# A change to a kernel

A Trainium2 kernel in raw Bass. Each change is traced through the code before it is run; then its result is given, and at the end why.

## The inputs

From the reference program:

~~~python
kernel_name = 'mk_seq_preln_d1_jaxref_r8_412ad1'
_drawn_inputs = setup_inputs
def setup_inputs(seed: int=0):
    np.random.seed(seed)
    _w = jnp.asarray
    def _L0_attn_setup():
        import jax, jax.numpy as jnp
        import numpy as np
        HIDDEN = 256
        N_HEADS = 16
        HEAD_DIM = HIDDEN // N_HEADS
        def rotate_half(x):
            x1, x2 = jnp.split(x, 2, axis=-1)
            return jnp.concatenate([-x2, x1], axis=-1)
        key = jax.random.key(seed)
        k0, k1, k2, k3, k4 = jax.random.split(key, 5)
        B, S = (1, 256)
        scale = 1.0 / np.sqrt(HIDDEN)
        return {'hidden_states': jax.random.normal(k0, (B, S, HIDDEN), dtype=jnp.float32), 'Wq': jax.random.normal(k1, (HIDDEN, HIDDEN), dtype=jnp.float32) * scale, 'Wk': jax.random.normal(k2, (HIDDEN, HIDDEN), dtype=jnp.float32) * scale, 'Wv': jax.random.normal(k3, (HIDDEN, HIDDEN), dtype=jnp.float32) * scale, 'Wo': jax.random.normal(k4, (HIDDEN, HIDDEN), dtype=jnp.float32) * scale, 'gate': jnp.zeros((1, N_HEADS, 1, 1), dtype=jnp.float32)}
    _L0_attn_in = _L0_attn_setup()
    def _L0_ffn_setup():
        import jax, jax.numpy as jnp
        import numpy as np
        B, S, H, F, E, K = (2, 128, 256, 688, 8, 2)
        key = jax.random.key(seed)
        k0, k1, k2, k3, k4 = jax.random.split(key, 5)
        x = jax.random.normal(k0, (B, S, H), dtype=jnp.float32)
        router_w = jax.random.normal(k1, (E, H), dtype=jnp.float32) * 0.02
        gate_w = jax.random.normal(k2, (E, F, H), dtype=jnp.float32) * 0.02
        up_w = jax.random.normal(k3, (E, F, H), dtype=jnp.float32) * 0.02
        down_w = jax.random.normal(k4, (E, H, F), dtype=jnp.float32) * 0.02
        return {'x': x, 'router_w': router_w, 'gate_w': gate_w, 'up_w': up_w, 'down_w': down_w}
    _L0_ffn_in = _L0_ffn_setup()
    _d = {'L0_attn_hidden_states': _L0_attn_in['hidden_states'], 'L0_attn_Wq': _L0_attn_in['Wq'], 'L0_attn_Wk': _L0_attn_in['Wk'], 'L0_attn_Wv': _L0_attn_in['Wv'], 'L0_attn_Wo': _L0_attn_in['Wo'], 'L0_attn_gate': _L0_attn_in['gate'], 'L0_ffn_router_w': _L0_ffn_in['router_w'], 'L0_ffn_gate_w': _L0_ffn_in['gate_w'], 'L0_ffn_up_w': _L0_ffn_in['up_w'], 'L0_ffn_down_w': _L0_ffn_in['down_w']}
    _x0 = _d['L0_attn_hidden_states']
    _d['L0_attn_hidden_states'] = jax.random.normal(jax.random.fold_in(jax.random.key(seed), 1), (1, 1024, 256), dtype=_x0.dtype)
    del _x0
    return _d
def setup_inputs(seed=0):
    import zlib
    import numpy as np
    out = dict(_drawn_inputs(seed))
    spreads = {'L0_attn_gate': (0.0, 0.8)}
    factors = {'L0_ffn_router_w': 3.276,
     'L0_ffn_gate_w': 2.879,
     'L0_ffn_up_w': 2.855,
     'L0_ffn_down_w': 2.86}
    for name, (base, spread) in spreads.items():
        noise = np.random.default_rng([zlib.crc32(name.encode()), seed]).standard_normal(out[name].shape)
        drawn = base * np.exp(spread * noise) if base else spread * noise
        out[name] = jnp.asarray(drawn.astype(out[name].dtype))
    for name, factor in factors.items():
        out[name] = (out[name] * factor).astype(out[name].dtype)
    return out
~~~

## The kernel

This version passes the check below. Parts that the changes do not touch are left out, as marked.

~~~python
from contextlib import ExitStack
import concourse.bass as bass
from concourse import mybir
from concourse.alu_op_type import AluOpType as ALU
import numpy as np
ACT = mybir.ActivationFunctionType
F32, BF16, U32, I32 = mybir.dt.float32, mybir.dt.bfloat16, mybir.dt.uint32, mybir.dt.int32
AX = mybir.AxisListType
P = 128
T, H, NH = 1024, 256, 16
HD = H // NH
TT, HB = T // P, H // P
HALF = T // 2
E, F, K = 8, 688, 2
FB = [P, P, P, P, 88, 88]
FO = [sum(FB[:i]) for i in range(len(FB))]
FN = F // 2
NTILE = (K * T + E * (P - 1)) // P
PAIRS = (NTILE - 1) // 2
NSLOT = (E * T) + P
ROW = H + 2
EPS = 1e-5
NQ = NH // 4
UNITS = 2 * NQ
STEPS = 32
GROUPS = 6
QPART = [0, 0, 1, 1, 0, 2]
KPART = [0, 1, 0, 1, 2, 0]
SROWS = GROUPS * HD
LEAD = 44
PEEL = 11
C_ID, C_MASK, C_TRI, C_LTI, C_J, C_IOTA = 0, 128, 256, 384, 448, 512
C_EVEN = C_IOTA + E
C_ROW0 = C_EVEN + PAIRS
C_PAD = C_ROW0 + NTILE + 1
C_TOK = C_PAD + 1
C_LIST = C_TOK + TT
C_TAU = C_LIST + E
NCONST = C_TAU + (NTILE + 1) * E
def constants():
# ... lines 41 to 47 left out
    c[:, C_J:C_J + E * E] = np.tile(np.arange(T // P) * P, E)
# ... lines 49 to 58 left out
def block_kernel(nc, x_d, w_d, rope_d, const_d, gate_d, router_d, gu_d, dn_d, out_d):
    ctx = ExitStack()
    with ctx:
        WORDS = 53200
        mem = ctx.enter_context(nc.sbuf_tensor("mem", [P, WORDS], F32))
        psum = ctx.enter_context(nc.psum_tensor("psum", [P, 8, 512], F32))
        def words(at, *shape, dt=F32, parts=P):
            n = int(np.prod(shape))
            v = mem[0:parts, at:at + (n if dt != BF16 else n // 2)]
            if dt != F32:
                v = v.bitcast(dt)
            names = "abcd"[:len(shape)]
            if len(shape) > 1:
                v = v.rearrange(f"p ({' '.join(names)}) -> p {' '.join(names)}",
                                **dict(zip(names, shape)))
            return v
        G = 0
        gu = words(G, E, HB, 2 * F)
        xn = words(G, TT, H)
        kfeat_tok = words(G, TT, H)
# ... lines 79 to 92 left out
        A = E * HB * 2 * F
# ... lines 94 to 99 left out
        def keep(*shape, dt=F32, parts=P):
            n = int(np.prod(shape))
            n = n if dt != BF16 else (n + 1) // 2
            v = words(at[0], *shape, dt=dt, parts=parts)
            at[0] += n
            return v
# ... lines 106 to 113 left out
        const = keep(NCONST)
        xn2 = keep(4, K, ROW)
        ident_b = keep(P, dt=BF16)
        state = keep(HB, P + 8)
# ... lines 118 to 170 left out
        hidT = keep(2, len(FB), P)
        xg = keep(2, ROW)
        xgT = keep(2, HB, P)
        yt = keep(2, H)
        assert at[0] <= b_end, at[0] - b_end
        ident = const[:, C_ID:C_ID + P]
        parts_d = nc.dram_tensor("parts_d", [2, 3, H, T], BF16).ap()
        xg_d = nc.dram_tensor("xg_d", [NSLOT, ROW], F32).ap()
        sum_d = nc.dram_tensor("sum_d", [T + P, H], F32).ap()
        def sem(name):
            return ctx.enter_context(nc.semaphore(name))
        x_in = [sem(f"x_in{i}") for i in range(4)]
        w_in = [sem(f"w_in{i}") for i in range(3)]
        rope_in, const_in, gate_in, wo_in, router_in = (sem(n) for n in
            ("rope_in", "const_in", "gate_in", "wo_in", "router_in"))
        ones_set, kst_set, xg_set, xg_filled = (sem(n) for n in ("ones_set", "kst_set", "xg_set", "xg_filled"))
        identb_ready = sem("identb_ready")
        dve_step = sem("dve_step")
# ... lines 189 to 192 left out
        part_out = [sem(f"part_out{i}") for i in range(4)]
        v_ps, v_ready = sem("v_ps"), sem("v_ready")
        neg_ready, relu_ready, nexp_ready, feat_ready = (sem(n) for n in
            ("neg_ready", "relu_ready", "nexp_ready", "feat_ready"))
        kft_ps, kft_ready, st_ps, st_ready, lin_ps, lin_read, lin_ready = (sem(n) for n in
            ("kft_ps", "kft_ready", "st_ps", "st_ready", "lin_ps", "lin_read", "lin_ready"))
        gexp_ready, gate_ready = sem("gexp_ready"), sem("gate_ready")
        k_in, q_in = sem("k_in"), sem("q_in")
        k0_in = sem("k0_in")
        sc_ps, max_ready, mhl_ready, mT_ps, mT_ready, mrow_in = (sem(n) for n in
            ("sc_ps", "max_ready", "mhl_ready", "mT_ps", "mT_ready", "mrow_in"))
        sct_ps, exp_ready, av_ps, osb_ready, v_staged = (sem(n) for n in
            ("sct_ps", "exp_ready", "av_ps", "osb_ready", "v_staged"))
        oT_ps, oT_read, mix_ready = sem("oT_ps"), sem("oT_read"), sem("mix_ready")
        combT_ps, combT_ready, wo_ps, x2_ready, xn2_ready, row_ready, xn2T_ps, xn2T_ready = (sem(n) for n in
# ... lines 208 to 210 left out
        sum_init, scattered = sem("sum_init"), sem("scattered")
        gu_in, dn_in = sem("gu_in"), sem("dn_in")
        xg_in = [sem("xg_in0"), sem("xg_in1")]
        xgT_ps, xgT_ready, gu_ps, silu_ready, hid_ready = (sem(n) for n in
# ... lines 215 to 218 left out
        QK_IDX = [(0, 0), (0, 1), (1, 0), (1, 1)]
        x_v = x_d.rearrange("o (n p) h -> p (o n) h", p=P)
        pv = parts_d.rearrange("w s (b p) t -> w s p b t", p=P)
        xg_rows = xg_d.rearrange("(n p) h -> n p h", p=P)
        banks = lambda i, n: psum[:, i:i + n, :].rearrange("p b c -> p (b c)")
        cols = lambda hf: slice(hf * HALF, (hf + 1) * HALF)
        ALL = STEPS * UNITS
        def attention(eng, steps):
            for t in range(PEEL):
                steps(0, t)
            with eng.Fori(0, NQ // 2) as i:
                for t in range(PEEL, 2 * STEPS + PEEL):
                    steps(i, t)
            for t in range(PEEL, NQ * STEPS):
                steps(NQ // 2, t)
        def bank(hf, idx):
            return idx if hf else 7
        POST = {NQ * STEPS + n: w for n, w in {
            13: ("combT", 0), 14: ("copy", 0), 15: ("combT", 1), 16: ("copy", 1),
            18: ("wo", 0), 19: ("add", 0), 27: ("wo", 1), 28: ("add", 1), 31: ("norm", 0),
            STEPS + 12: ("xn2T", 2), STEPS + 13: ("copy", 2), STEPS + 14: ("xn2T", 3),
            STEPS + 15: ("copy", 3), STEPS + 17: ("logits", 0), STEPS + 18: ("choose", 0),
            STEPS + 20: ("top", 0), STEPS + 28: ("rank", 0), STEPS + 29: ("place", 0)}.items()}
        def place(i, t):
            return 2 * i + t // STEPS, t % STEPS, 2 * STEPS * i + t
        block = ctx.enter_context(nc.Block())
        @block.sync
        def _(sp):
            for i in range(4):
                sp.dma_start(x[:, 2 * i:2 * i + 2, :], x_v[:, 2 * i:2 * i + 2, :]).then_inc(x_in[i], 16)
                if i == 1:
                    sp.dma_start(const, const_d).then_inc(const_in, 16)
            sp.dma_start(wqkv[:, 1], w_d[:, 1]).then_inc(w_in[1], 16)
            sp.dma_start(wo, w_d[:, 3]).then_inc(wo_in, 16)
            sp.dma_start(router, router_d).then_inc(router_in, 16)
            def parts_out(i):
                w, hf = QK_IDX[i]
                for s, ready in enumerate((hi_ready, mid_ready, lo_ready)):
                    sp.wait_ge(ready, i + 1)
                    sp.dma_start(pv[w, s][:, :, cols(hf)], parts[:, w, s, :, cols(hf)]).then_inc(part_out[i], 16)
            def k_stack(qd, done):
                for g in range(GROUPS):
                    src = parts_d[0, KPART[g]].rearrange("(q j r) t -> q r j t", j=4, r=HD)[qd]
                    sp.dma_start(kst[g * HD:(g + 1) * HD, qd], src).then_inc(done, 16)
            def q_stack(qd, hf, sl):
                for g in range(GROUPS):
                    src = parts_d[1, QPART[g]].rearrange("(q j r) t -> q r j t", j=4, r=HD)[qd]
                    sp.dma_start(qst[g * HD:(g + 1) * HD, sl], src[:, :, cols(hf)]).then_inc(q_in, 16)
            def max_rows(u, sl):
                sp.wait_ge(mT_ready, u + 1)
                for s in range(2):
                    dst = qst[SROWS + s:SROWS + s + 1, sl].rearrange("p j q -> p (j q)")
                    sp.dma_start(dst, mT[16 * s:16 * s + 16]).then_inc(mrow_in, 16)
            for i in range(3):
                parts_out(i)
            for i in range(2):
                sp.wait_ge(part_out[i], 48)
            k_stack(0, k0_in)
            sp.wait_ge(part_out[2], 48)
            q_stack(0, 0, 0)
            for qd in range(1, NQ):
                k_stack(qd, k_in)
                sp.wait_ge(q_in, 16 * GROUPS * qd)
                q_stack(qd, 0, qd)
            parts_out(3)
            sp.wait_ge(part_out[3], 48)
            max_rows(0, 0)
            max_rows(1, 1)
            with sp.Fori(1, NQ + 1) as u:
                sp.wait_ge(exp_ready, STEPS * u)
                sp.wait_ge(q_in, 16 * GROUPS * (u + 3))
                q_stack(u - 1, 1, (u + 3) % 4)
                max_rows(u + 1, (u + 1) % 4)
            max_rows(6, 2)
            max_rows(7, 3)
            for hf in range(2):
                sp.wait_ge(x2_ready, 2 * hf + 2)
                sp.dma_start(sum_d[hf * HALF:(hf + 1) * HALF].rearrange("(n p) h -> p n h", p=P),
                             x[:, 4 * hf:4 * hf + 4]).then_inc(sum_init, 16)
            sp.dma_start(sum_d[T:], x[:, 0]).then_inc(sum_init, 16)
            sp.wait_ge(scattered, 16 * K * TT)
            sp.wait_ge(expert_ready, 2)
            def load_xg(t, par):
                row = sp.value_load(row_i[0:1, bass.ts(t, 1)], min_val=0, max_val=E * T)
                sp.dma_start(xg[:, par], xg_d[bass.ds(row, P), :]).then_inc(xg_in[par], 16)
            load_xg(0, 0)
            load_xg(1, 1)
            pairs = sp.value_load(pairs_i[0:1, 0:1], min_val=1, max_val=PAIRS)
            with sp.Fori(0, PAIRS) as i:
                with sp.If_lt(sp.to_reg(i), pairs):
                    for r in (1, 2):
                        t = 2 * i + r
                        sp.wait_ge(xgT_ready, t)
                        load_xg(t + 1, (r + 1) % 2)
            sp.wait_ge(y_added, 32 * pairs + 16)
            sp.dma_start(out_d.rearrange("o (p n) h -> p (o n h)", p=P),
                         sum_d[0:T].rearrange("(p n) h -> p (n h)", p=P)).then_inc(out_done, 16)
            sp.wait_ge(out_done, 16)
        @block.gpsimd
        def _(pool):
            pool.memset(half_c, -0.5).then_inc(ones_set, 1)
            pool.memset(ones8, 1.0).then_inc(ones_set, 1)
            pool.memset(vst.rearrange("p a n j c -> p (a n j c)"), 1.0).then_inc(ones_set, 1)
            pool.wait_ge(ones_set, 3)
            def reciprocal_root(c, n):
                pool.wait_ge(var_ready, n)
                nc.gpsimd.tensor_tensor(rstd[:, c], rstd[:, c], half_c[:, c], ALU.pow).then_inc(rstd_ready, 1)
            for g in range(4):
                reciprocal_root(slice(2 * g, 2 * g + 2), g + 1)
            for i, (w, hf) in enumerate(QK_IDX):
                o, c = (kT, qT)[w], cols(hf)
                pool.wait_ge(rope_mul, i + 1)
                nc.gpsimd.tensor_tensor(o[:, 0, c], tmp[:, 0], tmp[:, 1], ALU.subtract)
                nc.gpsimd.tensor_tensor(o[:, 1, c], tmp[:, 2], tmp[:, 3], ALU.add).then_inc(rope_ready, 1)
            tv = tmp.rearrange("p (b h) c -> p b (h c)", b=HB)
            for i, dst in enumerate((kfeat, qfeat)):
                pool.wait_ge(relu_ready, i + 1)
                pool.wait_ge(nexp_ready, i + 1)
                if i == 1:
                    pool.wait_ge(v_ps, 4)
                nc.gpsimd.tensor_tensor(dst, relu, tv, ALU.add).then_inc(feat_ready, 1)
            def stage_v(u, sl, qd):
                src = v.rearrange("p n (q c) -> p q n c", q=NQ)[:, qd].rearrange("p n (j c) -> p n j c", c=HD)
                nc.gpsimd.tensor_copy(vst[:, sl, :, :, 0:HD], src).then_inc(v_staged, 1)
            pool.wait_ge(v_ready, 4)
            stage_v(0, 0, 0)
            stage_v(1, 1, 1)
            pool.wait_ge(xg_set, 1)
            pool.wait_ge(k_in, 16 * GROUPS * (NQ - 1))
            pool.dma_start(xg_d.rearrange("(n p) h -> p n h", p=P),
                           xn2[:, 0, 0:1].to_broadcast([P, NSLOT // P, ROW])).then_inc(xg_filled, 16)
            pool.wait_ge(lin_ps, 5)
            for i in range(4):
                pool.wait_ge(part_out[i], 48)
            for e in range(E - 1):
                pool.dma_start(gu[:, e], gu_d[:, e]).then_inc(gu_in, 16)
            with pool.Fori(1, NQ - 1) as i:
                for r in range(2):
                    pool.wait_ge(v_ready, 4)
                    pool.wait_ge(av_ps, 16 * i + 8 * (r - 1))
                    stage_v(2 * i + r, r, (2 * i + r) % NQ)
            def scatter(hf):
                pool.wait_ge(slot_ready, hf + 1)
                for n in range(4):
                    for k in range(K):
                        pool.indirect_dma_start(
                            out=xg_d, out_offset=bass.IndirectOffsetOnAxis(ap=slot[:, hf, k, n:n + 1], axis=0),
                            in_=xn2[:, n, k], in_offset=None).then_inc(scattered, 16)
            reciprocal_root(slice(0, 4), 5)
            for u in (UNITS - 2, UNITS - 1):
                pool.wait_ge(av_ps, 8 * (u - 1))
                stage_v(u, u % 2, u % NQ)
            pool.wait_ge(xg_filled, 16)
            scatter(0)
            pool.wait_ge(sct_ps, ALL)
            for c, (o, n) in enumerate(zip(FO, FB)):
                pool.dma_start(dn[0:n, c], dn_d[o:o + n]).then_inc(dn_in, 16)
            reciprocal_root(slice(4, 8), 6)
            scatter(1)
            pool.dma_start(gu[:, E - 1], gu_d[:, E - 1]).then_inc(gu_in, 16)
            pool.wait_ge(sum_init, 48)
            def add_y(t, par):
                pool.wait_ge(y_ready, t + 1)
                pool.sem_inc(y_taken, 1)
                pool.indirect_dma_start(
                    out=sum_d, out_offset=bass.IndirectOffsetOnAxis(ap=meta_y[:, par, 1:2], axis=0),
                    in_=yt[:, par], in_offset=None, compute_op=ALU.add).then_inc(y_added, 16)
                pool.wait_ge(y_added, 16 * t + 16)
            pool.wait_ge(expert_ready, 2)
            pairs = pool.value_load(pairs_i[0:1, 0:1], min_val=1, max_val=PAIRS)
            with pool.Fori(0, PAIRS) as i:
                with pool.If_lt(pool.to_reg(i), pairs):
                    for r in (0, 1):
                        add_y(2 * i + r, r)
            add_y(2 * pairs, 0)
        @block.scalar
        def _(act):
            act.dma_start(wqkv[:, 0], w_d[:, 0]).then_inc(w_in[0], 16)
            act.dma_start(rope, rope_d).then_inc(rope_in, 16)
            act.dma_start(gate, gate_d.to_broadcast([P, NH])).then_inc(gate_in, 16)
            act.dma_start(wqkv[:, 2], w_d[:, 2]).then_inc(w_in[2], 16)
            act.wait_ge(gate_in, 16)
            nc.scalar.activation(gate_e, gate, ACT.Exp, scale=-1.0).then_inc(gexp_ready, 1)
            for hf in range(2):
                for b in range(HB):
                    act.wait_ge(xnT_ps, 2 * hf + b + 1)
                    nc.scalar.copy(xnT[:, b, cols(hf)], psum[:, 2 * hf + b]).then_inc(xnT_ready, 1)
            for i, (w, hf) in enumerate(QK_IDX):
                act.wait_ge(rope_ready, i + 1)
                nc.scalar.copy(parts[:, w, 0, :, cols(hf)], (kT, qT)[w][:, :, cols(hf)]).then_inc(hi_ready, 1)
                if i == 2:
                    act.wait_ge(v_ps, 2)
                    for j in range(2):
                        nc.scalar.copy(v[:, 2 * j:2 * j + 2], psum[:, j].rearrange("p (n c) -> p n c", n=2)).then_inc(v_ready, 1)
                act.wait_ge(res_ready, i + 1)
                nc.scalar.copy(parts[:, w, 1, :, cols(hf)], resid[:, i % 2]).then_inc(mid_ready, 1)
                if i == 2:
                    act.wait_ge(v_ps, 4)
                    for j in range(2, 4):
                        nc.scalar.copy(v[:, 2 * j:2 * j + 2], psum[:, j].rearrange("p (n c) -> p n c", n=2)).then_inc(v_ready, 1)
            for i in range(2):
                act.wait_ge(rope_mul, 4) if i == 0 else act.wait_ge(feat_ready, 1)
                nc.scalar.activation(relu, (kT, qT)[i], ACT.Relu).then_inc(relu_ready, 1)
                act.wait_ge(neg_ready, i + 1)
                nc.scalar.activation(tmp, tmp, ACT.Exp).then_inc(nexp_ready, 1)
            for i in range(4):
                b, g = i // 2, i % 2
                act.wait_ge(kft_ps, i + 1)
                nc.scalar.copy(kfeat_tok[:, 4 * g:4 * g + 4, b * P:(b + 1) * P],
                               psum[:, 4 + i].rearrange("p (n c) -> p n c", n=4)).then_inc(kft_ready, 1)
            def turned_copy(hf, n):
                if n < 2:
                    act.wait_ge(combT_ps, 2 * hf + n + 1)
                    nc.scalar.copy(combT[:, n], psum[:, bank(hf, n)]).then_inc(combT_ready, 1)
                else:
                    act.wait_ge(xn2T_ps, 2 * hf + n - 1)
                    nc.scalar.copy(xn2T[:, n - 2], psum[:, bank(hf, n + 2)]).then_inc(xn2T_ready, 1)
            def second_exp(hf):
                act.wait_ge(top_ready, hf + 1)
                nc.scalar.activation(pw_e, pw_d, ACT.Exp).then_inc(pexp_ready, 1)
            def osb_copy(u, par):
                act.wait_ge(av_ps, 8 * u + 8)
                nc.scalar.copy(osb[:, par], psum[:, 6]).then_inc(osb_ready, 1)
            def steps(i, t):
                u, r, n = place(i, t)
                if t % 4 == 0 and t >= 8:
                    act.wait_ge(av_ps, 16 * i + t // 4 - 1)
                act.wait_ge(sct_ps, n + 1)
                nc.scalar.activation(prob[:, t % 8], psum[:, 4 + t % 2], ACT.Exp,
                                     scale=HD ** -0.5).then_inc(exp_ready, 1)
                if r == 3 and t > 3:
                    osb_copy(u - 1, (t // STEPS - 1) % 2)
                if isinstance(n, int) and n in POST:
                    f, k = POST[n]
# ... lines 453 to 463 left out
            def silu(t, par):
                act.wait_ge(gu_ps, t + 1)
                nc.scalar.activation(act_g[:, par].rearrange("p (b c) -> p b c", b=2),
                                     psum[:, 0:2, 0:FN], ACT.Silu).then_inc(silu_ready, 1)
            def weigh(t, par):
                act.wait_ge(y_ps, t + 1)
                nc.scalar.activation(yt[:, par], psum[:, 6, 0:H], ACT.Copy,
                                     scale=meta_y[:, par, 0:1].bitcast(F32)).then_inc(y_ready, 1)
            act.wait_ge(expert_ready, 2)
            pairs = act.value_load(pairs_i[0:1, 0:1], min_val=1, max_val=PAIRS)
            silu(0, 0)
            with act.Fori(0, PAIRS) as i:
                with act.If_lt(act.to_reg(i), pairs):
                    for r in (1, 2):
                        t = 2 * i + r
# ... lines 479 to 484 left out
        def _(dve):
            V = nc.vector
            chain = [0]
            def link(ins):
                chain[0] += 1
                ins.then_inc(dve_step, 1)
                dve.wait_ge(dve_step, chain[0])
            def moments(lo, hi):
                for n in range(lo, hi):
                    ins = V.bn_stats(stat[:, n], x[:, n])
                link(ins)
                for n in range(lo, hi):
                    ins = V.bn_aggr(mv[:, n], stat[:, n])
                link(ins)
                V.tensor_scalar(rstd[:, lo:hi], mv[:, lo:hi, 1], EPS, None, ALU.add).then_inc(var_ready, 1)
            def normalise(i):
                dve.wait_ge(rstd_ready, i + 1)
                for n in (2 * i, 2 * i + 1):
                    V.tensor_scalar(xn[:, n], x[:, n], mv[:, n, 0:1], rstd[:, n:n + 1],
                                    ALU.subtract, ALU.mult).then_inc(xn_ready, 1)
# ... lines 505 to 515 left out
            V.memset(ones_b, 1.0)
            V.memset(xn2[:, 0, 0, 0:H + 1], 0.0)
            V.tensor_copy(xn2[:, 0, 0, H + 1:ROW].bitcast(U32), const[:, C_PAD:C_PAD + 1]).then_inc(xg_set, 1)
            dve.wait_ge(gexp_ready, 1)
            link(V.tensor_scalar(gate_1, gate_e, 1.0, None, ALU.add))
# ... lines 521 to 523 left out
            def split(i):
                w, hf = QK_IDX[i]
                dve.wait_ge(hi_ready, i + 1)
                V.tensor_tensor(resid[:, i % 2], (kT, qT)[w][:, :, cols(hf)], parts[:, w, 0, :, cols(hf)],
                                ALU.subtract).then_inc(res_ready, 1)
                dve.wait_ge(mid_ready, i + 1)
                V.tensor_tensor(parts[:, w, 2, :, cols(hf)], resid[:, i % 2], parts[:, w, 1, :, cols(hf)],
                                ALU.subtract).then_inc(lo_ready, 1)
# ... lines 532 to 543 left out
            def score_side(i, t):
                u, s, _ = place(i, t)
                par, k, pair = t // STEPS % 2, s // 2, STEPS * i + t // 2
                if s % 2:
                    dve.wait_ge(sc_ps, pair + 1)
                    V.tensor_reduce(mx[:, par, k:k + 1], banks(2 * (k % 2), 2), AX.X, ALU.max).then_inc(max_ready, 1)
                if s == STEPS - 1:
                    dve.wait_ge(max_ready, pair + 1)
                    V.tensor_copy(mhl[:, 0], mx[:, par]).then_inc(mhl_ready, 1)
# ... lines 553 to 556 left out
            def max_turned(u):
                dve.wait_ge(mT_ps, u + 1)
                dve.wait_ge(mrow_in, 32 * u)
                V.tensor_copy(mT, psum[0:32, 7, 0:P // 2].bitcast(BF16)).then_inc(mT_ready, 1)
            tv = tmp.rearrange("p (b h) c -> p b (h c)", b=HB)
            def minimum(i):
                dve.wait_ge(rope_ready, 4)
                if i == 1:
                    dve.wait_ge(feat_ready, 1)
                V.tensor_scalar(tv, (kT, qT)[i], 0.0, None, ALU.min).then_inc(neg_ready, 1)
            def mask_state():
                dve.wait_ge(st_ps, 1)
                for b in range(HB):
                    V.tensor_tensor(state[:, b, 0:P], psum[:, 4, b * P:(b + 1) * P],
                                    const[:, C_MASK:C_MASK + P], ALU.mult)
                    ins = V.tensor_tensor(state[:, b, P:], psum[:, 5, b * 8:(b + 1) * 8],
                                          const[:, C_MASK:C_MASK + P:HD], ALU.mult)
                ins.then_inc(st_ready, 1)
            def lin_norm():
                dve.wait_ge(lin_ps, 1)
                V.tensor_copy(lin_den.rearrange("p n b h -> p (n b h)"), psum[:, 7, 0:TT * NH]).then_inc(lin_read, 1)
                dve.wait_ge(lin_read, 1)
                link(V.reciprocal(lin_r, lin_den))
                link(V.tensor_tensor(lin_den, lin_r, gate.rearrange("p (b h) -> p b h", b=HB).unsqueeze(1)
                                     .to_broadcast([P, TT, HB, 8]), ALU.mult))
                for j in range(4):
                    dve.wait_ge(lin_ps, j + 2)
                    by = lin_den[:, 2 * j:2 * j + 2].rearrange("p n b h -> p (n b h)")
                    V.tensor_tensor(lin[:, 2 * j:2 * j + 2].rearrange("p n (h c) -> p (n h) c", c=HD),
                                    psum[:, 4 + j].rearrange("p (h c) -> p h c", c=HD),
                                    by.unsqueeze(2).to_broadcast([P, 2 * NH, HD]), ALU.mult).then_inc(lin_ready, 1)
            minimum(0)
            for s in range(LEAD):
                score_side(0, s)
                if s == 7:
                    minimum(1)
            mask_state()
            lin_norm()
            def mix(u, qd, hf):
                o = psum[:, 7].rearrange("p (b j c) -> p b j c", b=4, j=4)
                dve.wait_ge(oT_ps, u + 1)
                V.reciprocal(den_r, o[:, :, :, HD]).then_inc(oT_read, 1)
                dve.wait_ge(oT_read, 4 * u + 1)
                om = omg.rearrange("p (q j) -> p q j", q=NQ)[:, qd]
                V.tensor_tensor(den_g, den_r, om.unsqueeze(1).to_broadcast([P, 4, 4]), ALU.mult).then_inc(oT_read, 1)
                dve.wait_ge(oT_read, 4 * u + 2)
                dst = comb.rearrange("p n (q c) -> p q n c", q=NQ)[:, qd]
                V.tensor_tensor(dst.rearrange("p n (j c) -> p n j c", c=HD), o[:, :, :, 0:HD],
                                den_g.unsqueeze(3).to_broadcast([P, 4, 4, HD]), ALU.mult).then_inc(oT_read, 1)
                dve.wait_ge(oT_read, 4 * u + 3)
                src = lin[:, 4 * hf:4 * hf + 4].rearrange("p n (q c) -> p q n c", q=NQ)[:, qd]
                V.tensor_tensor(dst, dst, src, ALU.add).then_inc(oT_read, 1)
            def add_x(hf, n):
                dve.wait_ge(wo_ps, 2 * hf + n + 1)
                c = slice(4 * hf + 2 * n, 4 * hf + 2 * n + 2)
                V.tensor_tensor(x[:, c], x[:, c], psum[:, bank(hf, 2 + n)].rearrange("p (n c) -> p n c", n=2),
                                ALU.add).then_inc(x2_ready, 1)
                dve.wait_ge(x2_ready, 2 * hf + n + 1)
            def second_norm(hf):
                dve.wait_ge(rstd_ready, 5 + hf)
                if hf:
                    dve.wait_ge(scattered, 16 * K * 4)
                else:
                    dve.wait_ge(xg_filled, 16)
                for n in range(4):
                    m = 4 * hf + n
                    for k in range(K):
                        V.tensor_scalar(xn2[:, n, k, 0:H], x[:, m], mv[:, m, 0:1], rstd[:, m:m + 1],
                                        ALU.subtract, ALU.mult).then_inc(xn2_ready, 1)
            def choose(hf):
                dve.wait_ge(lg_ps, hf + 1)
                V.tensor_copy(lg, psum[:, bank(hf, 6), 0:4 * E].rearrange("p (n e) -> p n e", e=E)).then_inc(lg_read, 1)
                dve.wait_ge(lg_read, hf + 1)
                for n in range(4):
                    ins = V.max(top[:, n], lg[:, n])
                link(ins)
                V.tensor_tensor(pw_d, top[:, :, 1], top[:, :, 0], ALU.subtract).then_inc(top_ready, 1)
                for n in range(4):
                    ins = V.max_index(topi[:, n], top[:, n], lg[:, n])
                link(ins)
                link(V.tensor_copy(topf, topi[:, :, 0:K]))
                iota = const[:, C_IOTA:C_IOTA + E].unsqueeze(1).to_broadcast([P, 4, E])
                for k in range(K):
                    ins = V.tensor_tensor(onehot[:, k], topf[:, :, k:k + 1].to_broadcast([P, 4, E]), iota, ALU.is_equal)
                link(ins)
                V.tensor_tensor(chosen[:, 4 * hf:4 * hf + 4], onehot[:, 0], onehot[:, 1], ALU.add).then_inc(chosen_ready, 1)
            def place_rows(hf):
                dve.wait_ge(pexp_ready, hf + 1)
                link(V.tensor_scalar(pw_s, pw_e, 1.0, None, ALU.add))
                link(V.reciprocal(xn2[:, :, 0, H], pw_s))
                V.tensor_tensor(xn2[:, :, 1, H], xn2[:, :, 0, H], pw_e, ALU.mult)
                for k in range(K):
                    V.tensor_copy(xn2[:, :, k, H + 1].bitcast(U32), const[:, C_TOK + 4 * hf:C_TOK + 4 * hf + 4])
                dve.wait_ge(rank_ps, hf + 1)
                link(V.tensor_tensor(pos, psum[:, bank(hf, 7), 0:4 * E].rearrange("p (n e) -> p n e", e=E),
                                     const[:, C_LIST:C_LIST + E].unsqueeze(1).to_broadcast([P, 4, E]), ALU.add))
                for k in range(K):
                    ins = V.tensor_tensor(sel[:, k], onehot[:, k], pos, ALU.mult)
                link(ins)
                link(V.tensor_reduce(slot_f, sel, AX.X, ALU.add))
                V.tensor_copy(slot[:, hf], slot_f).then_inc(slot_ready, 1)
            def steps(i, t):
                u, r, n = place(i, t)
                if not (isinstance(n, int) and n + LEAD >= ALL):
                    score_side(i, t + LEAD)
                elif n + LEAD == ALL + 5:
                    max_turned(UNITS - 1)
                if r == 10 and t > 10:
                    unit = u - 1
                    mix(unit, (u + 3) % NQ, 0 if not isinstance(n, int) or unit < NQ else 1)
                if isinstance(n, int) and n in POST:
                    f, k = POST[n]
                    if f == "add":
                        add_x(0, k)
                        if k == 1:
                            moments(0, 4)
                    if f == "norm":
                        second_norm(0)
                    if f == "choose":
                        choose(0)
# ... lines 677 to 686 left out
            link(V.tensor_copy(cnt, psum[:, 5, 0:E]))
            link(V.tensor_tensor(cmp, cnt.unsqueeze(2).to_broadcast([P, E, E]),
                                 const[:, C_J:C_J + E * E].rearrange("p (e j) -> p e j", e=E), ALU.is_gt))
            link(V.tensor_reduce(tiles, cmp, AX.X, ALU.add))
            link(V.tensor_tensor(cmp, tiles.unsqueeze(1).to_broadcast([P, E, E]),
                                 const[:, C_LTI:C_LTI + E * E].rearrange("p (e j) -> p e j", e=E), ALU.mult))
            link(V.tensor_reduce(cum, cmp, AX.X, ALU.add))
            link(V.tensor_tensor(even, cum[:, E - 1:E].to_broadcast([P, PAIRS]), const[:, C_EVEN:C_EVEN + PAIRS], ALU.is_ge))
            link(V.tensor_reduce(pairs_f, even, AX.X, ALU.add))
            V.tensor_copy(pairs_i, pairs_f)
            link(V.tensor_tensor(tau, cum.unsqueeze(1).to_broadcast([P, NTILE + 1, E]),
                                 const[:, C_TAU:].rearrange("p (n e) -> p n e", e=E), ALU.is_le))
            V.tensor_reduce(ex_f, tau, AX.X, ALU.add)
            link(V.tensor_tensor(tau_n, tau, tiles.unsqueeze(1).to_broadcast([P, NTILE + 1, E]), ALU.mult))
            link(V.tensor_reduce(ex_n, tau_n, AX.X, ALU.add))
            V.tensor_scalar(ex_i, ex_f, float(E - 1), None, ALU.min).then_inc(expert_ready, 1)
# ... lines 703 to 706 left out
            def xgT_copy(t, par):
                dve.wait_ge(xgT_ps, t + 1)
                V.tensor_copy(meta[:, par], xg[:, par, H:ROW].bitcast(U32))
                V.tensor_copy(xgT[:, par], psum[:, 7, 0:HB * P].rearrange("p (b c) -> p b c", b=HB)).then_inc(xgT_ready, 1)
            def hidden(t, par):
                dve.wait_ge(silu_ready, t + 1)
                V.tensor_tensor(hid[:, par].rearrange("p (b c) -> p b c", b=2),
                                act_g[:, par].rearrange("p (b c) -> p b c", b=2),
                                psum[:, 2:4, 0:FN], ALU.mult).then_inc(hid_ready, 1)
            def hidT_copy(t, par):
                dve.wait_ge(hidT_ps, t + 1)
                V.tensor_copy(hidT[:, par, 0:4], psum[:, 4].rearrange("p (c t) -> p c t", c=4))
                V.tensor_copy(hidT[0:FB[4], par, 4:6], psum[0:FB[4], 5, 0:2 * P].rearrange("p (c t) -> p c t", c=2)
                              ).then_inc(hidT_ready, 1)
# ... lines 721 to 727 left out
            hidT_copy(0, 0)
            with dve.Fori(0, PAIRS) as i:
                with dve.If_lt(dve.to_reg(i), pairs):
                    for r in (1, 2):
                        t = 2 * i + r
# ... lines 733 to 739 left out
        def _(pe):
            def mm(*a, **k):
                return nc.tensor.matmul(*a, **k)
# ... lines 743 to 768 left out
            def lin_turn():
                pe.wait_ge(feat_ready, 1)
                pe.wait_ge(rope_mul, 4)
                for b in range(HB):
                    for g in range(2):
                        for n in range(4):
                            ins = nc.tensor.transpose(psum[:, 4 + 2 * b + g, n * P:(n + 1) * P],
                                                      kfeat[:, b, (4 * g + n) * P:(4 * g + n + 1) * P], ident)
                        ins.then_inc(kft_ps, 1)
            def lin_state():
                pe.wait_ge(kft_ready, 4)
                pe.wait_ge(ones_set, 2)
                pe.wait_ge(v_ready, 4)
                for b in range(HB):
                    for n in range(TT):
                        mm(psum[:, 4, b * P:(b + 1) * P], kfeat_tok[:, n, b * P:(b + 1) * P],
                           v[:, n, b * P:(b + 1) * P], start=(n == 0), stop=(n == TT - 1))
                    for n in range(TT):
                        ins = mm(psum[:, 5, b * 8:(b + 1) * 8], kfeat_tok[:, n, b * P:(b + 1) * P], ones8,
                                 start=(n == 0), stop=(n == TT - 1))
                ins.then_inc(st_ps, 1)
# ... lines 790 to 806 left out
            def score(i, t):
                u, s, _ = place(i, t)
                k, kh = s // 2, s % 2
                j, qb = k // 4, k % 4
                pair = STEPS * i + t // 2
                if s == 0:
                    pe.wait_ge(q_in, 16 * GROUPS * (u + 1))
                if kh == 0 and t >= 4:
                    pe.wait_ge(max_ready, pair - 1)
                ins = mm(psum[:, 2 * (k % 2) + kh], qst[0:SROWS, u % 4, j, qb * P:(qb + 1) * P],
                         kst[0:SROWS, u % NQ, j, cols(kh)], start=True, stop=True)
                if kh:
                    ins.then_inc(sc_ps, 1)
            def turn_max(u, first=False):
                pe.wait_ge(mhl_ready, 2 * u + 2)
                nc.tensor.transpose(psum[0:32, 7, 0:P // 2].bitcast(BF16),
                                    mhl.rearrange("p s k -> p (s k)"), ident_b).then_inc(mT_ps, 1)
            def score_t(i, t):
                u, r, n = place(i, t)
                kb, j = r // 4, r % 4
                if r == 0:
                    pe.wait_ge(mrow_in, 32 * (u + 1))
                if t >= 2:
                    pe.wait_ge(exp_ready, n - 1)
                mm(psum[:, 4 + t % 2], kst[0:SROWS + 2, u % NQ, j, kb * P:(kb + 1) * P],
                   qst[0:SROWS + 2, u % 4, j], start=True, stop=True).then_inc(sct_ps, 1)
            def product(i, g):
                u, kb = 2 * i + g // 8, g % 8
                pe.wait_ge(exp_ready, 2 * STEPS * i + 4 * g + 4)
                if kb == 0:
                    if g:
                        pe.wait_ge(osb_ready, u)
                    pe.wait_ge(v_staged, u + 1)
                for j in range(4):
                    ins = mm(psum[32 * j:32 * j + 32, 6], vst[:, g // 8 % 2, kb, j], prob[:, (4 * g + j) % 8],
                             start=(kb == 0), stop=(kb == 7), skip_group_check=True)
                ins.then_inc(av_ps, 1)
            def turn_o(u, par):
                pe.wait_ge(osb_ready, u + 1)
                pe.wait_ge(mT_ready, u + 2 if not isinstance(u, int) else min(u + 2, UNITS))
                if isinstance(u, int) and u == NQ:
                    pe.wait_ge(x2_ready, 2)
                if isinstance(u, int) and u == NQ + 1:
                    pe.wait_ge(slot_ready, 1)
                for b in range(4):
                    ins = nc.tensor.transpose(psum[:, 7, b * P:(b + 1) * P], osb[:, par, b * P:(b + 1) * P], ident)
                ins.then_inc(oT_ps, 1)
            def post(hf, f, k):
                if f == "combT":
                    pe.wait_ge(oT_read, 4 * (4 * hf + 4))
                    if k == 1 and not hf:
                        pe.wait_ge(combT_ready, 1)
                    for n in range(4):
                        ins = nc.tensor.transpose(psum[:, bank(hf, k), n * P:(n + 1) * P],
                                                  comb[:, n, k * P:(k + 1) * P], ident)
                    ins.then_inc(combT_ps, 1)
                if f == "wo":
                    pe.wait_ge(combT_ready, 2 * hf + 2)
                    pe.wait_ge(wo_in, 16)
                    if k and not hf:
                        pe.wait_ge(mT_ready, NQ + 2)
                    for n in range(2):
                        for b in range(HB):
                            ins = mm(psum[:, bank(hf, 2 + k), n * H:(n + 1) * H],
                                     combT[:, b, (2 * k + n) * P:(2 * k + n + 1) * P], wo[:, b],
                                     start=(b == 0), stop=(b == HB - 1))
                    ins.then_inc(wo_ps, 1)
                if f == "xn2T":
                    b = k - 2
                    pe.wait_ge(xn2_ready, 8 * (hf + 1))
                    if not hf:
                        pe.wait_ge(xn2T_ready, 1) if b else pe.wait_ge(oT_read, 4 * (NQ + 1))
                    for n in range(4):
                        ins = nc.tensor.transpose(psum[:, bank(hf, 4 + b), n * P:(n + 1) * P],
                                                  xn2[:, n, 0, b * P:(b + 1) * P], ident)
                    ins.then_inc(xn2T_ps, 1)
                if f == "logits":
                    pe.wait_ge(xn2T_ready, 2 * hf + 2)
                    pe.wait_ge(router_in, 16)
                    for n in range(4):
                        for b in range(HB):
                            ins = mm(psum[:, bank(hf, 6), n * E:(n + 1) * E], xn2T[:, b, n * P:(n + 1) * P],
                                     router[:, b], start=(b == 0), stop=(b == HB - 1))
                    ins.then_inc(lg_ps, 1)
                if f == "rank":
                    if not hf:
                        pe.wait_ge(mT_ready, NQ + 3)
                    pe.wait_ge(chosen_ready, hf + 1)
                    o = psum[:, bank(hf, 7), 0:4 * E]
                    c = chosen[:, 4 * hf:4 * hf + 4].rearrange("p n e -> p (n e)")
                    mm(o, tri_b, c, start=True, stop=False)
                    for n in range(4 * hf + 3):
                        m = max(n - 4 * hf + 1, 0)
                        ins = mm(o[:, m * E:].rearrange("p (n e) -> p n e", e=E), ones_b,
                                 chosen[:, n:n + 1].to_broadcast([P, 4 - m, E]), start=False,
                                 stop=(n == 4 * hf + 2))
                    if hf:
                        for n in range(TT):
                            ins = mm(psum[:, 5, 0:E], ones_b, chosen[:, n], start=(n == 0), stop=(n == TT - 1))
                    ins.then_inc(rank_ps, 1)
            pe.wait_ge(kst_set, 1)
            pe.wait_ge(identb_ready, 1)
            pe.wait_ge(v_ready, 4)
            pe.wait_ge(k0_in, 16 * GROUPS)
            for s in range(LEAD):
                if s == STEPS:
                    pe.wait_ge(k_in, 16 * GROUPS * (NQ - 1))
                score(0, s)
                if s == 9:
                    lin_turn()
                if s == 17:
                    lin_state()
                if s == 35:
                    pe.wait_ge(kft_ready, 4)
                    turn_max(0)
            pe.wait_ge(mT_ready, 1)
            lin_out()
            pe.wait_ge(lin_ready, 4)
            pe.wait_ge(ones_set, 3)
            def steps(i, t):
                u, r, n = place(i, t)
                score_t(i, t)
                if not (isinstance(n, int) and n + LEAD >= ALL):
                    score(i, t + LEAD)
                if t % 4 == 1 and t > 1:
                    product(i, t // 4 - 1)
                if r == 8 and t > 8:
                    turn_o(u - 1, (t // STEPS - 1) % 2)
                if (t + LEAD) % STEPS == 3:
                    m = 2 * i + (t + LEAD) // STEPS - 1
                    if not (isinstance(n, int) and n + LEAD > ALL + 3):
                        pe.wait_ge(oT_read, 4 * (m - 1))
                        if isinstance(m, int) and m == NQ + 1:
                            pe.wait_ge(x2_ready, 1)
                        if isinstance(m, int) and m == NQ + 2:
                            pe.wait_ge(lg_read, 1)
                        turn_max(m)
                if isinstance(n, int) and n in POST:
                    post(0, *POST[n])
            attention(pe, steps)
            product(NQ // 2, NQ * STEPS // 4 - 1)
            pe.wait_ge(oT_read, 4 * (UNITS - 1))
            turn_o(UNITS - 1, 1)
            for f, k in (("combT", 0), ("combT", 1), ("wo", 0), ("wo", 1), ("xn2T", 2), ("xn2T", 3),
                         ("logits", 0), ("rank", 0)):
                post(1, f, k)
            def load_expert(t):
                return pe.value_load(ex_i[0:1, bass.ts(t, 1)], min_val=0, max_val=E - 1)
            def gate_up(t, par, e, first=False):
                pe.wait_ge(xgT_ready, t + 1)
                if not first:
                    pe.wait_ge(hid_ready, t)
                for c in range(4):
                    for b in range(HB):
                        ins = mm(psum[:, c, 0:FN], xgT[:, par, b], gu[:, e, b, c * FN:(c + 1) * FN],
                                 start=(b == 0), stop=(b == HB - 1))
                ins.then_inc(gu_ps, 1)
            def turn_x(par, loads):
                pe.wait_ge(xg_in[par], 16 * loads)
                for b in range(HB):
                    ins = nc.tensor.transpose(psum[:, 7, b * P:(b + 1) * P], xg[:, par, b * P:(b + 1) * P], ident)
                ins.then_inc(xgT_ps, 1)
            def turn_hidden(t, par):
                pe.wait_ge(hid_ready, t + 1)
                for c, (o, n) in enumerate(zip(FO, FB)):
                    ins = nc.tensor.transpose(psum[0:n, 4 + c // 4, (c % 4) * P:(c % 4 + 1) * P],
                                              hid[:, par, o:o + n], ident)
                ins.then_inc(hidT_ps, 1)
            def down(t, par, e):
                pe.wait_ge(hidT_ready, t + 1)
                pe.wait_ge(y_ready, t)
                for c, n in enumerate(FB):
                    ins = mm(psum[:, 6, 0:H], hidT[0:n, par, c], dn[0:n, c, e], start=(c == 0),
                             stop=(c == len(FB) - 1))
                ins.then_inc(y_ps, 1)
# ... lines 982 to 985 left out
            turn_x(1, 1)
            pe.wait_ge(gu_in, 16 * E)
            gate_up(0, 0, load_expert(0), first=True)
            turn_hidden(0, 0)
            pe.wait_ge(dn_in, 16 * len(FB))
            with pe.Fori(0, PAIRS) as i:
                with pe.If_lt(pe.to_reg(i), pairs):
                    for r in (1, 2):
                        t = 2 * i + r
# ... lines 995 to 999 left out
def kernel(**inputs):
# ... lines 1001 to 1019 left out
    args = [nc.dram_tensor(n, a.shape, mybir.dt.from_np(a.dtype), kind="ExternalInput").ap()
            for n, a in arrays.items()]
    args.append(nc.dram_tensor("out", [1, T, H], F32, kind="ExternalOutput").ap())
# ... lines 1023 to 1025 left out
~~~

## The check

Each version is built for the chip and then run in the instruction-level simulator with its race detector on. The run must end, and the outputs must be finite and agree with the reference within bounds. A version can fail by a data race, a semaphore race, a deadlock, NaN or inf, wrong values, a read of memory that it has not written, or a refusal by the build. The simulator fills memory that was never written with NaN and refuses most reads of bytes that still belong to an earlier tile. The race detector takes semaphore waits and drains, with what follows from them, as order. Queue order serves between TensorE's matmuls and transposes, except in the row-tile case below; on another engine it does not order a compute instruction's write after an earlier compute instruction's read, whatever the distance. It also counts as data races, when nothing orders them, two engines on one PSUM bank and 32-partition quadrant, reads included; two matmuls from different row tiles of one tiling mode into one bank and quadrant; and two Pool instructions in which different Q7 cores both read or both write the same 16 partitions, the cores being counted from each operand's start partition. A wait on an engine's compute instruction covers its earlier compute instructions. Most reads of SBUF or PSUM bytes last written under another tensor's name are refused, padding included.

## Change 1, to the kernel above

~~~diff
--- before.py
+++ after.py
@@ -278,6 +278,7 @@
             q_stack(0, 0, 0)
             for qd in range(1, NQ):
                 k_stack(qd, k_in)
+                sp.wait_ge(k_in, 16 * GROUPS * qd)
                 sp.wait_ge(q_in, 16 * GROUPS * qd)
                 q_stack(qd, 0, qd)
             parts_out(3)
@@ -344,19 +345,26 @@
             stage_v(0, 0, 0)
             stage_v(1, 1, 1)
             pool.wait_ge(xg_set, 1)
-            pool.wait_ge(k_in, 16 * GROUPS * (NQ - 1))
-            pool.dma_start(xg_d.rearrange("(n p) h -> p n h", p=P),
-                           xn2[:, 0, 0:1].to_broadcast([P, NSLOT // P, ROW])).then_inc(xg_filled, 16)
             pool.wait_ge(lin_ps, 5)
             for i in range(4):
                 pool.wait_ge(part_out[i], 48)
-            for e in range(E - 1):
-                pool.dma_start(gu[:, e], gu_d[:, e]).then_inc(gu_in, 16)
-            with pool.Fori(1, NQ - 1) as i:
-                for r in range(2):
-                    pool.wait_ge(v_ready, 4)
-                    pool.wait_ge(av_ps, 16 * i + 8 * (r - 1))
-                    stage_v(2 * i + r, r, (2 * i + r) % NQ)
+            def fill(lo, hi):
+                pool.dma_start(xg_d[lo:hi].rearrange("(n p) h -> p n h", p=P),
+                               xn2[:, 0, 0:1].to_broadcast([P, (hi - lo) // P, ROW])).then_inc(xg_filled, 16)
+            for e in range(E):
+                for m in range(2):
+                    pool.wait_ge(av_ps, 4 * e + m + 1)
+                    if m == 0:
+                        fill(e * T, (e + 1) * T)
+                    elif e < E - 1:
+                        pool.dma_start(gu[:, e], gu_d[:, e]).then_inc(gu_in, 16)
+                    else:
+                        fill(E * T, NSLOT)
+                if e in (2, 4, 6):
+                    u = e // 2 + 1
+                    stage_v(u, u % 2, u % NQ)
+            pool.wait_ge(av_ps, 8 * NQ)
+            stage_v(NQ + 1, (NQ + 1) % 2, 1)
             def scatter(hf):
                 pool.wait_ge(slot_ready, hf + 1)
                 for n in range(4):
@@ -909,12 +917,10 @@
             pe.wait_ge(v_ready, 4)
             pe.wait_ge(k0_in, 16 * GROUPS)
             for s in range(LEAD):
-                if s == STEPS:
-                    pe.wait_ge(k_in, 16 * GROUPS * (NQ - 1))
                 score(0, s)
-                if s == 9:
+                if s == 27:
                     lin_turn()
-                if s == 17:
+                if s == 39:
                     lin_state()
                 if s == 35:
                     pe.wait_ge(kft_ready, 4)
~~~

### Trace

1. The diff, hunk by hunk.
 - Sync: adds `sp.wait_ge(k_in, 16 * GROUPS * qd)` after each `k_stack(qd, k_in)`.
 - Pool: drops its own `k_in` wait. The single fill of `xg_d` becomes nine fills, each with `.then_inc(xg_filled, 16)`. Seven `gu` loads are spread between them, paced by `av_ps`. The `Fori` that staged V for units 2 to 5 becomes unrolled calls on `vst` and `v_staged`.
 - PE: drops the `k_in` wait at `s == STEPS`, moves `lin_turn` from s=9 to 27 and `lin_state` from 17 to 39 (banks 4 to 7, `kft_ps`, `st_ps`).

2. Sync `k_in`. For qd=1 six DMAs raise it to 96 and the wait is for 96, with nothing else in flight on it. For qd=2 it is 192, for qd=3 it is 288. Each value is the full total issued so far, so only those DMAs can meet the wait.

3. Does PE still see `kst[:, 1]` before reading it? `score(0, 32)` has u=1 and waits for `q_in` at 192. The second `q_stack` is issued only after `k_in` reached 96, so `q_in` = 192 implies that K stack 1 landed. Unit 2 waits for 288, behind `k_in` 192; unit 3 waits for 384, behind 288. Unit 0 keeps `k0_in`. `score_t` trails `score` by 44 steps. The removed PE wait is covered.

4. Does moving `lin_turn` to s=27 lock anything? It waits for `feat_ready` 1 and `rope_mul` 4. DVE's `minimum(0)` runs before its score loop, and `feat_ready` 1 needs neither `kft_ps` nor any later score. ACT reaches `kft_ps` only after both relu and exp passes; their second half needs `minimum(1)`, placed by DVE after s=7. DVE's first tensor_reduce calls wait only for scores that PE issues before 27. No cycle.

5. Bank 7: `lin_turn` writes banks 4 to 7, ACT copies them, and PE waits for `kft_ready` 4 before `turn_max(0)` at s=35 writes bank 7. At s=39 `lin_state` writes banks 4 and 5, after the same `kft_ready` 4. Scores use banks 0 to 3. PE then waits for `mT_ready` 1 before `lin_out`. DVE's `mask_state` comes after its 44 score sides and waits for `st_ps`; PE's scores 40 to 43 need maxima that DVE gives before that. The printed order closes. Part of `score_side` and the body of `lin_out` are left out.

6. V staging. Unit 2 (slot 0) is staged after `av_ps` 10, where unit 0's reads end at 8. Unit 3 (slot 1) comes after 18, against 16. Unit 4 comes after 26, against 24. Unit 5 comes after 32, against 32. PE needs `v_staged` 3 only for product 17, when `av_ps` is 16 at least, and Pool needs only 10. The later products have the same lead: unit 3 needs product 18 of 24, unit 4 needs 26 of 32. For unit 5, product 33 waits for a staging that needs only 32. The removed in-loop `v_ready` 4 stands earlier on Pool. No overwrite and no deadlock.

7. Fill shapes. Each e fills rows `e * T` to `(e + 1) * T`: 1024 rows, n=8, source broadcast to [P, 8, ROW]. At e=7, m=1 rows 8192 to 8320 are filled, n=1. Together they cover NSLOT = 8320. HBM destinations are disjoint. The source is `xn2[:, 0, 0:1]`, written under `xg_set`, which Pool still awaits.

8. `gu` loads. `lin_ps` 5 and all four `part_out` waits remain in front, and slices 0 to 6 are the ones loaded before. The last slice stays behind `sct_ps` ALL. The seven loads still raise `gu_in` by 112 and the eighth makes 128, PE's wait. The dropped Pool `k_in` wait guarded Sync's K stacks, which write `kst`; the printed fill and `gu` loads touch neither.

9. Who waits on `xg_filled`? The total is now 9 * 16 = 144. DVE's `second_norm(0)` still has `dve.wait_ge(xg_filled, 16)`, and Pool before `scatter(0)` still has `pool.wait_ge(xg_filled, 16)`. In the passing version 16 was the whole total of one DMA.

10. Are the fills ordered with one another? Fill 0 is issued at `av_ps` 1, fill 1 at 5, fill 2 at 9, and the last two at 29 and 30. Between them Pool waits only on `av_ps`, never on `xg_filled`. The Trainium skill, in its DMA page, says that DMAs sharing an issuing queue are not ordered in completion, and that with two in flight on one semaphore the later one's engine increments can fill the count for the earlier. So a count of 16 may be made of parts of several fills. `second_norm(0)` runs at step 159, after product 32 or so, with nine unordered increments possible. The wait can be met by different increments.

11. What does that wait guard? DVE then writes `xn2[:, 0, 0, 0:H]`, which fills 1 to 8 read as their source. `av_ps` orders only their issue, not their completion. Fill 8 is issued near `av_ps` 30 and nothing DVE awaits covers its reads. Likewise `scatter(0)` writes rows of `xg_d` that a late fill may overwrite. Could another wait close it? `rstd_ready` 5 follows Pool's earlier issue, which is not DMA completion. It stays open, so a data race accompanies the semaphore fault.

12. Ranking. Both faults sit at the same place and hold on every schedule as far as ordering goes. The wait for 16 on a semaphore that nine unordered DMAs raise comes first in DVE's stream, and the guarded `xn2` write follows it. The base kernel gives partial waits their own semaphores, `k0_in` apart from `k_in` and four `x_in`, and elsewhere waits for full totals, which fits a detector that reports the ambiguous wait. Values may well come out right in the simulator, since the fills are old by step 159. The forecast is a semaphore race on `xg_filled`, with the data race on `xn2` or `xg_d` the close second.

Verdict before the run: it fails with a semaphore race (chance of passing: 4 in 100).

### Result

The version failed with a semaphore race.

~~~text
SemaphoreRace: DVE (I-1812) waits for semaphore $115 xg_filled >= 16, which can be met by Pool (I-407) (incremented it to 16) and also by Pool (I-440) (incremented it to 144): on hardware the wait may pass after either.
~~~

## Trying a fix

Steps 9 and 10 found it. DVE (I-1812) is the wait in `second_norm(0)`; Pool (I-407) is fill 0, raising `xg_filled` to 16, and Pool (I-440) the ninth, reaching 144. Both waits for 16, Pool's before `scatter(0)` included, need the full total, 16 * (E + 1).

~~~diff
--- before.py
+++ after.py
@@ -377,5 +377,5 @@
                 pool.wait_ge(av_ps, 8 * (u - 1))
                 stage_v(u, u % 2, u % NQ)
-            pool.wait_ge(xg_filled, 16)
+            pool.wait_ge(xg_filled, 16 * (E + 1))
             scatter(0)
             pool.wait_ge(sct_ps, ALL)
@@ -626,5 +626,5 @@
                     dve.wait_ge(scattered, 16 * K * 4)
                 else:
-                    dve.wait_ge(xg_filled, 16)
+                    dve.wait_ge(xg_filled, 16 * (E + 1))
                 for n in range(4):
                     m = 4 * hf + n
~~~

Eight fills of T rows and one of P rows give exactly 144, so every fill must land before `xn2` or `xg_d` is rewritten. The last fill needs only `av_ps` 30, which PE reaches well before step 159, so no cycle is expected. The remaining risk is a second fault hidden behind the first, likely in left-out lines or in the overlay of `gu`; the printed waits leave none open. Chance of passing: 88 in 100.

The patched version passed the check.

The run confirms that waits for 144 end the semaphore race and that the build and schedule close without a cycle; the patched version was not run on a chip. The patch cures the fault and keeps the spread fills and loads, giving up nothing of the change. Both hunks went in together, so neither is proven alone: `scatter(0)` also waits for `slot_ready` 1, which follows DVE's wait. The printed code shows no other place to mend.

## Why change 1 failed

In the passing kernel one DMA made the whole 16, so that count proved the only fill complete.

The deciding rule, from the message and the Trainium skill's DMA page: a wait must not be satisfiable by different DMAs in flight.

On a chip, by the same page, DVE could overwrite `xn2[:, 0, 0]` while a late fill reads it, and a late fill could land on rows that `scatter(0)` wrote.

The trace in hindsight. Steps 9 and 10 decided it.

Step 6 is false in "For unit 5, product 33 waits for a staging that needs only 32". Product 33 opens unit 4; unit 5 opens at product 41, and its staging needs 32. The no-deadlock conclusion holds.

Step 10 is loose in "after product 32 or so": PE has issued 38 products before the second `wo` post that DVE awaits.

Step 12 is false in "elsewhere waits for full totals": `scattered, 16 * K * 4` is 128 of 256.

The result confirms the semaphore fault. Step 11's data race on `xn2` or `xg_d` was not reported; the patched version lacks it, since both waits require 144. Step 5 partly rested on left-out lines.

To carry over. When one DMA is split into several on the same semaphore, recount the total and check every wait that kept the old number. A wait guarding all the parts needs the full sum. A smaller count is definite when the later parts are ordered after the wait itself, or after the completion of the parts that it counts, but that count then covers only those earlier parts.
